# A change to a kernel

A Trainium2 kernel in raw Bass. Each change is traced through the code before it is run; then its result is given, and at the end why.

## The inputs

From the reference program:

~~~python
kernel_name = 'mk_rec_standalone_d1_rec_r8_f56a24'
_drawn_inputs = setup_inputs
def setup_inputs(seed: int=0):
    np.random.seed(seed)
    _w = jnp.asarray
    def _rec_inputs():
        import jax
        import jax.numpy as jnp
        _rk = jax.random.key(seed)
        r_users = jax.random.randint(jax.random.fold_in(_rk, 1), (1024,), 19, 49991, jnp.int32)
        return r_users
    r_users = _rec_inputs()
    def _L0_rec_setup():
        import jax, jax.numpy as jnp
        import numpy as np
        NUM_USERS = 6250
        NUM_ITEMS = 12500
        N_NODES = NUM_USERS + NUM_ITEMS
        NNZ = 250000
        LATENT = 64
        MINI = 16
        N_LAYERS = 3
        BATCH = 1024
        def _propagate(all_emb, rows, cols, vals):
            acc = all_emb
            x = all_emb
            for _ in range(N_LAYERS):
                x = jax.ops.segment_sum(vals[:, None] * x[cols], rows, num_segments=N_NODES)
                acc = acc + x
            return acc / (N_LAYERS + 1)
        def _upsample_nearest(x):
            idx = jnp.arange(LATENT) * MINI // LATENT
            return x[:, idx]
        key = jax.random.key(seed)
        ks = jax.random.split(key, 10)
        return {'emb_user': 0.1 * jax.random.normal(ks[0], (NUM_USERS, LATENT), jnp.float32), 'emb_item': 0.1 * jax.random.normal(ks[1], (NUM_ITEMS, LATENT), jnp.float32), 'bias_user': jnp.zeros((NUM_USERS, 1), jnp.float32), 'bias_item': jnp.zeros((NUM_ITEMS, 1), jnp.float32), 'mm_emb_user': 0.1 * jax.random.normal(ks[2], (NUM_USERS, MINI), jnp.float32), 'mm_emb_item': 0.1 * jax.random.normal(ks[3], (NUM_ITEMS, MINI), jnp.float32), 'graph_vals': jax.random.uniform(ks[4], (NNZ,), jnp.float32) / 32.0, 'users': jax.random.randint(ks[5], (BATCH,), 0, NUM_USERS, jnp.int32), 'graph_rows': jax.random.randint(ks[6], (NNZ,), 0, N_NODES, jnp.int32), 'graph_cols': jax.random.randint(ks[7], (NNZ,), 0, N_NODES, jnp.int32)}
    _L0_rec_all = _L0_rec_setup()
    _L0_rec_in = {k: v for k, v in _L0_rec_all.items() if k in ('emb_user', 'emb_item', 'bias_user', 'bias_item', 'mm_emb_user', 'mm_emb_item', 'graph_vals', 'graph_rows', 'graph_cols')}
    del _L0_rec_all
    return {'r_users': r_users, 'L0_rec_emb_user': _L0_rec_in['emb_user'], 'L0_rec_emb_item': _L0_rec_in['emb_item'], 'L0_rec_bias_user': _L0_rec_in['bias_user'], 'L0_rec_bias_item': _L0_rec_in['bias_item'], 'L0_rec_mm_emb_user': _L0_rec_in['mm_emb_user'], 'L0_rec_mm_emb_item': _L0_rec_in['mm_emb_item'], 'L0_rec_graph_vals': _L0_rec_in['graph_vals'], 'L0_rec_graph_rows': _L0_rec_in['graph_rows'], 'L0_rec_graph_cols': _L0_rec_in['graph_cols']}
def setup_inputs(seed=0):
    import zlib
    import numpy as np
    out = dict(_drawn_inputs(seed))
    spreads = {'L0_rec_bias_user': (0.0, 0.44), 'L0_rec_bias_item': (0.0, 0.1)}
    factors = {'L0_rec_emb_user': 8.0,
     'L0_rec_emb_item': 8.0,
     'L0_rec_mm_emb_user': 8.0,
     'L0_rec_mm_emb_item': 8.0,
     'L0_rec_graph_vals': 8.0}
    for name, (base, spread) in spreads.items():
        noise = np.random.default_rng([zlib.crc32(name.encode()), seed]).standard_normal(out[name].shape)
        drawn = base * np.exp(spread * noise) if base else spread * noise
        out[name] = jnp.asarray(drawn.astype(out[name].dtype))
    for name, factor in factors.items():
        out[name] = (out[name] * factor).astype(out[name].dtype)
    return out
~~~

## The kernel

This version passes the check below. Parts that the changes do not touch are left out, as marked.

~~~python
import itertools
from contextlib import ExitStack
import concourse.bass as bass
from concourse import mybir
FP32 = mybir.dt.float32
BF16 = mybir.dt.bfloat16
I32 = mybir.dt.int32
ALU = mybir.AluOpType
ACT = mybir.ActivationFunctionType
AX = mybir.AxisListType
P = 128
USERS, ITEMS, F, MINI = 6250, 12500, 64, 16
# ... lines 13 to 16 left out
TILES = -(-NODES // P)
LOG_N = 18
WIDE = (1 << LOG_N) // P
LOG_WIDE = LOG_N - 7
# ... lines 21 to 24 left out
SUPERS = -(-TILES // 2)
BLOCK = 4
CHUNK = P * BLOCK
RUNS = TILES + 2
PAD = BLOCK - 1
PER_SUPER = PAD * (RUNS - 1) + CHUNK - 1
# ... lines 31 to 34 left out
HALF = 64
ROWS_M = 3 * HALF
MWIDE = 16 * ROWS_M
CHUNKS_M = 4 * ROWS_M
SKIP = CHUNKS_M - REAL
CH0 = SKIP // 8 * 8
CHUNKS = CHUNKS_M - CH0
# ... lines 42 to 66 left out
WITHIN = {7: 0, 8: 1, 2: 2, 3: 3, 4: 4, 5: 5, 6: 6, 0: 7, 1: 8, 9: 9, 10: 10}
# ... lines 68 to 77 left out
PARTS = 3
XT = PARTS * F
NB = 500
MT = BATCH // P
# ... lines 82 to 88 stand in the diff
    user_rows = nc.dram_tensor("user_rows", [P * UTILES, F], FP32)
    out_v = out.rearrange("(p m) n -> p m n", m=MT)
    posts_flat = posts.rearrange("r w -> (r w)")
    with ExitStack() as ctx:
        def sb(name, shape, dt):
            return ctx.enter_context(nc.sbuf_tensor(name, shape, dt))
        def sem(name):
            return ctx.enter_context(nc.semaphore(name))
        store = sb("store", [P, (TILES + 1) * XT // 2], FP32)
        new = sb("new", [P, TILES * F], FP32)
        total = sb("total", [P, TILES * F], FP32)
        ring = sb("ring", [P, 10400], FP32)
        new3 = new[:, :].rearrange("p (t f) -> p t f", f=F)
        total3 = total[:, :].rearrange("p (t f) -> p t f", f=F)
        xparts = store[:, :].bitcast(BF16).rearrange("p (t x f) -> p t x f", x=PARTS, f=F)
        xflat = store[:, :].bitcast(BF16)
        keys = [store[:, b * MWIDE:(b + 1) * MWIDE] for b in range(2)]
        loads = [store[:, (2 + b) * MWIDE:(3 + b) * MWIDE] for b in range(2)]
        blank = store[:, 4 * MWIDE:4 * MWIDE + 4 * ROW]
# ... lines 108 to 110 left out
        hot_words = HG * (SUPERS + VALUES) // 2
        hots = [total[:, 2 * T + s * hot_words:2 * T + (s + 1) * hot_words].bitcast(BF16) for s in range(2)]
        col_b = total[:, 7028:7028 + T // 2].bitcast(BF16)
        row_b = total[:, 8008:8008 + T // 2].bitcast(BF16)
        mini = ring[:, 0:TILES * MINI].rearrange("p (t m) -> p t m", m=MINI)
        bits_a = ring[:, 2400:2400 + T].bitcast(I32)
        bits_b = ring[:, 4400:4400 + T].bitcast(I32)
        value_no = ring[:, 6400:6400 + VALUES * HG // 2].bitcast(BF16).rearrange("p (v c) -> p v c", c=HG)
        nom_i = ring[0:SUPERS, 7500:7650].bitcast(I32)
        each_i = ring[0:SUPERS, 7660:7660 + PER_SUPER].bitcast(I32)
        run_i = ring[0:SUPERS, 8620:8620 + PAD * (RUNS - 1)].bitcast(I32)
        edge_f = ring[0:1, 9100:9100 + B_EDGE]
        edge_i = ring[0:1, 9800:9800 + EXTRA].bitcast(I32)
        def table(a, n, rows_=SUPERS):
            return total[0:rows_, a:a + n]
        W = RUNS + 1
        cum, nom, start, taken = (table(a * 160, W) for a in range(4))
        start_i = table(640, W).bitcast(I32)
        incl, blocks, delta = (table(800 + a * 160, RUNS) for a in range(3))
        each, run_f, key_f = (table(1300 + a * 960, PER_SUPER) for a in range(3))
# ... lines 131 to 145 stand in the diff
        xt = [ring[:, 2048 + s * XT:2048 + (s + 1) * XT].bitcast(BF16) for s in range(4)]
        hot = [ring[:, 2816 + s * CHUNK:2816 + (s + 1) * CHUNK].bitcast(BF16).rearrange("p (k e) -> p k e", k=2) for s in range(4)]
# ... lines 148 to 161 stand in the diff
        pieces = [[ring[:, 4128 + (s * 3 + x) * 512:4128 + (s * 3 + x + 1) * 512].bitcast(BF16).rearrange("p (u w) -> p u w", w=2 * F)
                   for x in range(3)] for s in range(2)]
        spread = [ring[:, 7200 + s * 1024:7200 + (s + 1) * 1024].bitcast(BF16).rearrange("p (q l g) -> p q l g", q=2, g=8) for s in range(2)]
        lanes_t = [ring[:, 9248 + s * 8:9256 + s * 8].bitcast(BF16) for s in range(2)]
        rated = ring[:, 0:MT * NB].rearrange("p (m n) -> p m n", n=NB)
        flat = ring[:, 0:MT * NB]
        staging = ring[:, 4000:6048]
        u1, u2, u3, u12, u3b = (ring[:, 6048 + a * 512:6048 + (a + 1) * 512].bitcast(BF16) for a in range(5))
        who_emb = ring[:, 8608:9120].rearrange("p (m f) -> p m f", f=F)
        items_12 = xflat[:, 0:ITEMS]
        items_33 = xflat[:, ITEMS:2 * ITEMS]
        items_3b = new[:, :].bitcast(BF16)[:, 0:ITEMS]
# ... lines 174 to 178 left out
        iota_i = sb("iota_i", [P, RUNS], I32)
        iota_r = sb("iota_r", [P, RUNS], FP32)
        iota_l = sb("iota_l", [P, P], FP32)
        lane_i = sb("lane_i", [P, 1], I32)
        lane_f = sb("lane_f", [P, 3], FP32)
        late = sb("late", [P, 1], FP32)
        ident = sb("ident", [P, P], FP32)
        earlier = sb("earlier", [P, SUPERS], FP32)
        ones_f = sb("ones_f", [P, P], FP32)
        zeros = sb("zeros", [P, RUNS], FP32)
        wide_lane = sb("wide_lane", [P, P, 8], BF16)
        turn_i = sb("turn_i", [P, 8], I32)
        gray_i = sb("gray_i", [P, 1], I32)
        turn = sb("turn", [P, 8], FP32)
        back = sb("back", [P, 2], FP32)
        rank_i = sb("rank_i", [P, 2], I32)
        rank_f = sb("rank_f", [P, 2], FP32)
        edges = sb("edges", [P, 4], FP32)
        unit_no = sb("unit_no", [P, UCOLS], I32)
        unit_tile = sb("unit_tile", [P, UCOLS], FP32)
        unit_word = sb("unit_word", [P, UCOLS], I32)
        who = sb("who", [P, MT], I32)
# ... lines 201 to 214 stand in the diff
        s_blank = sem("s_blank")
        s_zeroed = sem("s_zeroed")
        s_rows = sem("s_rows")
        s_cols = sem("s_cols")
# ... lines 219 to 228 left out
        s_blocks = sem("s_blocks")
        s_perrow = sem("s_perrow")
        s_dkeys = sem("s_dkeys")
        s_dkout = sem("s_dkout")
# ... lines 233 to 239 stand in the diff
        s_load = sem("s_load")
        s_ahead = sem("s_ahead")
        s_lturn = sem("s_lturn")
        s_turned = sem("s_turned")
        s_novals = sem("s_novals")
        s_lanes = sem("s_lanes")
        s_lanesd = sem("s_lanesd")
# ... lines 247 to 250 left out
        s_x1 = sem("s_x1")
        s_xr = sem("s_xr")
        s_x2 = sem("s_x2")
        s_x3 = sem("s_x3")
# ... lines 255 to 268 stand in the diff
        s_msg = sem("s_msg")
        s_scat = [sem(f"s_scat{h}") for h in range(2)]
        s_got = [sem(f"s_got{s}") for s in range(2)]
        s_spread = sem("s_spread")
# ... lines 273 to 308 left out
        def pair(of, bit, way):
            at = WITHIN[bit] if way == 1 or bit < LOG_WIDE else bit - LOG_WIDE
# ... lines 311 to 325 left out
        def by_row(of, p):
            if p == 2 * HALF:
                return of[:, WIDE:MWIDE].rearrange("p (k o s) -> p s o k", o=2, s=HALF)
            s, n = (HALF + P0, HALF - P0) if p == P0 else (0, HALF)
            return of[:, 0:WIDE].rearrange("p (o k s) -> p s o k", o=2, s=P)[:, s:s + n, :, :]
        MSTEPS_HIGH = [16, 15, 14, 13, 12, 11, 10, 9]
        MSTEPS_LOW = [8, 7, 6, 5, 4, 3, 2, 1, 0]
# ... lines 333 to 352 left out
        AT_LOW = (AT_M2 + len(MSTEPS_LOW)) % 2
# ... lines 354 to 357 left out
        def _(sp):
# ... lines 359 to 365 left out
            for dst, ue, ie, s in ((new3, emb_u, emb_i, s_emb), (mini, mm_u, mm_i, s_mini)):
# ... lines 367 to 370 left out
                sp.dma_start(dst[0:I_LAST, TILES - 1, :], ie[I_FIRST + I_TILES * P:ITEMS, :]).then_inc(s, 16)
            sp.wait_ge(s_blank, 5)
            per = POSTS // P // 4
            posts_v = posts[0:POSTS, :].rearrange("(p k r) w -> p k (r w)", p=P, r=4)
            for a, b in ((0, per // 4), (per // 4, per // 2), (per // 2, 3 * per // 4), (3 * per // 4, per)):
                sp.dma_start(posts_v[:, a:b, :], blank.rearrange("p (o w) -> p o w", o=1).broadcast_to([P, b - a, 4 * ROW])).then_inc(s_zeroed, 16)
            sp.wait_ge(s_uword, 1)
# ... lines 378 to 385 stand in the diff
            sp.dma_start(dummies_d[0:1, B_LEN - EXTRA:B_LEN], edge_i).then_inc(s_dkout, 16)
            sp.wait_ge(s_dkout, 48)
            halves = dummies_d.rearrange("o (p h e) -> (o p) h e", h=2, e=1024)
            for h in range(2):
                sp.dma_start(b_raw.bitcast(I32)[h * HALF + B_FIRST:(h + 1) * HALF, :], halves[:, h, :]).then_inc(s_bload, 16)
# ... lines 391 to 393 left out
            sp.wait_ge(s_lanes, 1)
            by_row = lanes_d.rearrange("o (p e) -> (o p) e", e=WIDE)
            for a, b, s in ((0, HALF, HALF), (HALF, 2 * HALF, 0)):
# ... lines 397 to 404 stand in the diff
                sp.wait_ge(s_x3, (layer + 1) * SPLITS)
                with sp.Fori(0, BODIES) as i:
                    for h in range(2):
                        sp.wait_ge(s_hots, i * 8 + (done + h * 4 + 4))
# ... lines 409 to 421 stand in the diff
                    for s in range(2):
                        sp.wait_ge(s_p3, i * 4 + (layer * 2 * ITERS + 2 * s + 2))
                        sp.sem_inc(s_sppace, 1)
                        sp.wait_ge(s_spread, i * 2 + (layer * ITERS + s + 1))
                        sp.sem_inc(s_sppace, 1)
                        sp.dma_start(got[s], posts_flat[bass.ds(i * (2 * IU * UB * ROW) + s * IU * UB * ROW, IU * UB * ROW)].rearrange(
                            "(u p w) -> p u w", u=IU, w=HROW)).then_inc(s_got[s], 16)
            sp.wait_ge(s_tot, TOT_DONE)
            sp.dma_start(user_rows.rearrange("(p t) f -> p (t f)", p=P), total[:, 0:UTILES * F]).then_inc(s_urows, 16)
            sp.wait_ge(s_biasd, 48)
            sp.dma_start(items_3b[F:F + 3, :], bias_parts[:, :]).then_inc(s_biast, 16)
            with sp.Fori(0, ITEMS // NB) as j:
                for m in range(MT):
                    sp.wait_ge(s_sig, j * MT + (MT + m + 1))
                    sp.dma_start(out_v[:, m, bass.ds(j * NB, NB)], rated[:, m, :]).then_inc(s_out[m], 16)
            for m in range(MT):
                sp.wait_ge(s_out[m], 16 * (ITEMS // NB))
        @block.scalar
        def _(act):
# ... lines 441 to 443 left out
            act.dma_start(bias_f[:, :], bias_i.rearrange("(p n) -> p n", p=125)).then_inc(s_bias, 16)
            act.dma_start(who[:, :], users.rearrange("(p m) -> p m", m=MT)).then_inc(s_who, 16)
            steps = turns = at = 0
            def ahead():
# ... lines 448 to 454 left out
                nc.scalar.activation(loads[1 - at][:, 0:WIDE], loads[at][:, 0:WIDE], ACT.Copy).then_inc(s_ahead, 1)
# ... lines 456 to 461 left out
            for k, second_way, first_way in PASSES:
                if second_way:
                    bring()
                    turns, at = turns + 1, 1 - at
                    for j in second_way:
                        ahead()
                        steps, at = steps + 1, 1 - at
                    bring()
                    turns, at = turns + 1, 1 - at
                for j in first_way:
                    ahead()
                    steps, at = steps + 1, 1 - at
            act.wait_ge(s_load, SORT_STEPS)
            for b in range(4):
                act.wait_ge(s_turned, TN_M1 + 6 + b + 1)
                nc.scalar.activation(loads[AT_M1][:, b * 512:(b + 1) * 512], psum[:, 6 + b % 2, :], ACT.Copy).then_inc(s_lturn, 1)
            def ahead_m(n, at):
                act.wait_ge(s_load, n)
                nc.scalar.activation(loads[1 - at], loads[at], ACT.Copy).then_inc(s_ahead, 1)
# ... lines 481 to 486 left out
            for b in range(6):
                act.wait_ge(s_turned, TN_M2 + 6 + b + 1)
                nc.scalar.activation(loads[AT_M2][:, b * 512:(b + 1) * 512], psum[:, 6 + b % 2, :], ACT.Copy).then_inc(s_lturn, 1)
# ... lines 490 to 493 left out
            for b in range(6):
                act.wait_ge(s_turned, TN_M3 + 6 + b + 1)
                nc.scalar.activation(loads[AT_M3][:, b * 512:(b + 1) * 512], psum[:, 6 + b % 2, :], ACT.Copy).then_inc(s_lturn, 1)
# ... lines 497 to 506 left out
            for layer in range(LAYERS):
# ... lines 508 to 515 left out
                with act.Fori(0, BODIES) as i:
                    for n in range(8):
# ... lines 518 to 520 left out
                        act.wait_ge(s_sent, i * 8 + (done + n + 5))
# ... lines 522 to 570 left out
            act.sem_inc(s_sig, MT)
# ... lines 572 to 582 left out
        def _(pool):
            pool.iota(iota_i[:, :], pattern=[[1, RUNS]], base=0, channel_multiplier=0).then_inc(s_const, 1)
            pool.iota(lane_i[:, :], pattern=[[1, 1]], base=0, channel_multiplier=1).then_inc(s_const, 1)
            pool.iota(unit_no[:, :], pattern=[[1, UCOLS]], base=0, channel_multiplier=UCOLS).then_inc(s_const, 1)
            pool.iota(nom_i[:, 0:RUNS], pattern=[[PAD, RUNS]], base=0, channel_multiplier=PER_SUPER).then_inc(s_const, 1)
            pool.iota(nom_i[:, RUNS:RUNS + 1], pattern=[[1, 1]], base=PER_SUPER, channel_multiplier=PER_SUPER).then_inc(s_const, 1)
# ... lines 589 to 594 left out
            pool.iota(order_i, pattern=[[P, CHUNKS]], base=(CH0 - SKIP) * P, channel_multiplier=0).then_inc(s_orders, 1)
            pool.wait_ge(s_zeroed, 64)
            for layer in range(LAYERS):
# ... lines 598 to 601 left out
                with pool.Fori(0, BODIES) as i:
                    for n in range(8):
                        h, c = n // 4, n % 4
                        pool.wait_ge(s_msg, i * 8 + (done + n + 9))
                        pool.sem_inc(s_pace, 1)
# ... lines 607 to 609 left out
                with pool.Fori(0, ITERS // 2) as i:
                    for s in range(2):
                        it = layer * ITERS + s
                        for q in range(2):
# ... lines 614 to 617 left out
                            pool.tensor_tensor(less[s][:, u, :], got[s][:, u, 0:2 * F], pieces[s][0][:, u, :], ALU.subtract).then_inc(s_r1, 1)
                        for q in range(2):
                            u = slice(4 * q, 4 * q + 4)
                            pool.wait_ge(s_p2, i * 4 + (it * 2 + q + 1))
                            pool.tensor_tensor(pieces[s][2][:, u, :], less[s][:, u, :], pieces[s][1][:, u, :], ALU.subtract).then_inc(s_p3, 1)
            pool.wait_ge(s_whoidx, 1)
            for m in range(MT):
                pool.indirect_dma_start(
                    out=who_bias[:, m:m + 1], out_offset=None, in_=bias_u[:, :],
                    in_offset=bass.IndirectOffsetOnAxis(ap=who_i[:, 0, m:m + 1], axis=0)).then_inc(s_whobias, 16)
            pool.wait_ge(s_urows, 16)
            for m in range(MT):
                pool.indirect_dma_start(
                    out=who_emb[:, m, :], out_offset=None, in_=user_rows[:, :],
                    in_offset=bass.IndirectOffsetOnAxis(ap=who_i[:, 3, m:m + 1], axis=0)).then_inc(s_uemb, 16)
        @block.vector
        def _(dve):
            chain = [0]
            def link(ins):
                chain[0] += 1
                ins.then_inc(s_dve, 1)
                dve.wait_ge(s_dve, chain[0])
# ... lines 640 to 650 left out
            dve.sem_inc(s_blank, 1)
# ... lines 652 to 659 left out
            nc.vector.tensor_scalar(earlier[:, :], iota_l[:, 0:SUPERS], lane_f[:, 0:1], None, ALU.is_gt).then_inc(s_ready, 1)
# ... lines 661 to 680 left out
            def hot_group(i, s, first):
# ... lines 682 to 687 left out
                nc.vector.tensor_tensor(hots[s][:, split:split + VALUES * HG].rearrange("p (v c) -> p v c", c=HG), of[1].broadcast_to([P, VALUES, HG]),
                                        value_no[:, :, :], ALU.is_equal).then_inc(s_hot, 1)
# ... lines 690 to 695 left out
            key_i = keys[0].bitcast(I32)
# ... lines 697 to 711 left out
            nc.vector.tensor_tensor(new4, new4, small.broadcast_to([P, TILES * MINI, F // MINI]), ALU.add).then_inc(s_x0, 1)
# ... lines 713 to 721 left out
            dve.sem_inc(s_sums, 1)
# ... lines 723 to 732 left out
            link(nc.vector.tensor_tensor(taken[:, RUNS:W], taken[:, RUNS:W], late[0:SUPERS, :], ALU.add))
            nc.vector.tensor_scalar(blocks[:, 0:TILES], blocks[:, 0:TILES], 1.0 / BLOCK, None, ALU.mult).then_inc(s_blocks, 1)
            body = PAD * (RUNS - 1)
            nc.vector.tensor_tensor(key_f[:, 0:body].rearrange("p (r e) -> p r e", e=PAD),
                                    taken[:, 1:RUNS].rearrange("p (r o) -> p r o", o=1).broadcast_to([SUPERS, RUNS - 1, PAD]),
                                    each[:, 0:body].rearrange("p (r e) -> p r e", e=PAD), ALU.is_le)
            link(nc.vector.tensor_scalar(key_f[:, body:], each[:, body:], taken[:, RUNS:W], float(256 - (RUNS - 1)), ALU.is_ge, ALU.mult))
            nc.vector.tensor_tensor(key_f[:, 0:body], key_f[:, 0:body], run_f[:, 0:body], ALU.add)
            link(nc.vector.tensor_scalar(key_f[:, body:], key_f[:, body:], edges[0:SUPERS, 0:1], None, ALU.add))
# ... lines 742 to 746 left out
            link(nc.vector.tensor_scalar(units_i, per_tile, float(UB - 1), None, ALU.add))
            link(nc.vector.tensor_scalar(units_i, units_i, UB.bit_length() - 1, None, ALU.logical_shift_right))
            link(nc.vector.tensor_copy(units, units_i))
            link(nc.vector.tensor_tensor_scan(upto, units, zeros[:, 0:TILES], 0.0, ALU.add, ALU.add))
            link(nc.vector.tensor_tensor(base, upto, units, ALU.subtract))
            nc.vector.memset(delta, float(POSTS + (SKIP - CH0) * P))
# ... lines 753 to 758 stand in the diff
            link(nc.vector.tensor_reduce(unit_tile[:, :], below, AX.X, ALU.add))
            nc.vector.tensor_scalar(unit_word[:, :], unit_tile[:, :], float(TILES - 1), float(F),
                                    ALU.min, ALU.mult).then_inc(s_uword, 1)
            dve.wait_ge(s_who, 16)
            link(nc.vector.tensor_copy(who_f[:, 0, :], who[:, :]))
            link(nc.vector.tensor_scalar(who_f[:, 1, :], who_f[:, 0, :], 0.0, float(USERS), ALU.is_lt, ALU.mult))
            link(nc.vector.tensor_tensor(who_f[:, 2, :], who_f[:, 0, :], who_f[:, 1, :], ALU.add))
            link(nc.vector.tensor_scalar(who_i[:, 0, :], who_f[:, 2, :], 0.0, float(USERS - 1), ALU.max, ALU.min))
            nc.vector.tensor_scalar(who_i[:, 1, :], who_i[:, 0, :], P - 1, None, ALU.bitwise_and)
            link(nc.vector.tensor_scalar(who_i[:, 2, :], who_i[:, 0, :], 7, None, ALU.logical_shift_right))
            nc.vector.scalar_tensor_tensor(who_i[:, 3, :], who_i[:, 1, :], float(UTILES), who_i[:, 2, :],
                                           ALU.mult, ALU.add).then_inc(s_whoidx, 1)
            dve.wait_ge(s_bias, 16)
            link(nc.vector.tensor_copy(bias_p[:, 0, :], bias_f[:, :]))
            link(nc.vector.tensor_tensor(bias_r[:, :], bias_f[:, :], bias_p[:, 0, :], ALU.subtract))
            link(nc.vector.tensor_copy(bias_p[:, 1, :], bias_r[:, :]))
            nc.vector.tensor_tensor(bias_p[:, 2, :], bias_r[:, :], bias_p[:, 1, :], ALU.subtract).then_inc(s_biasp, 1)
            steps = turns = at = 0
            def flips(k):
                of = keys[at][:, 0:WIDE]
# ... lines 779 to 790 left out
                elif k < LOG_N:
                    nc.vector.tensor_scalar(of, of, turn[:, k - LOG_WIDE - 1:k - LOG_WIDE], None, ALU.mult).then_inc(s_flip, 1)
                else:
                    nc.vector.tensor_scalar(of, of, back[:, 1:2], None, ALU.mult).then_inc(s_flip, 1)
# ... lines 795 to 822 left out
            def bring():
                for b in range(4):
                    dve.wait_ge(s_turned, 8 * turns + b + 1)
                    nc.vector.tensor_copy(keys[1 - at][:, b * 512:(b + 1) * 512], psum[:, 4 + b, :]).then_inc(s_key, 1)
            dve.wait_ge(s_vals, 32)
            for k, second_way, first_way in PASSES:
# ... lines 829 to 831 left out
                if second_way:
                    bring()
                    turns, at = turns + 1, 1 - at
                    for j in second_way:
                        step(j, 2)
                        steps, at = steps + 1, 1 - at
                    bring()
                    turns, at = turns + 1, 1 - at
                for j in first_way:
                    step(j, 1)
                    steps, at = steps + 1, 1 - at
# ... lines 843 to 848 left out
            nc.vector.memset(loads[AT_M1][:, WIDE:MWIDE], 0.0).then_inc(s_novals, 1)
            for b in range(6):
                dve.wait_ge(s_turned, TN_M1 + b + 1)
                of, to = psum[:, 6 + b % 2, :], keys[AT_M1][:, b * 512:(b + 1) * 512]
                nc.vector.tensor_scalar(to, of, -1.0 if b < 4 else 1.0, None, ALU.mult).then_inc(s_key, 1)
# ... lines 854 to 866 left out
            def merge(n, j, way, keyed, at):
                low, high = merged(keys[at], j, way)
# ... lines 869 to 871 left out
                compare(n, keyed, low, high, *merged(keys[1 - at], j, way), mask)
                follow(n, n, *merged(loads[at], j, way), *merged(loads[1 - at], j, way), mask)
# ... lines 874 to 876 left out
            for b in range(6):
                dve.wait_ge(s_turned, TN_M2 + b + 1)
                nc.vector.tensor_copy(keys[AT_M2][:, b * 512:(b + 1) * 512], psum[:, 6 + b % 2, :]).then_inc(s_key, 1)
            for q, j in enumerate(MSTEPS_LOW):
                merge(n, j, 1, KEY_M2 + q, (AT_M2 + q) % 2)
# ... lines 882 to 888 stand in the diff
            dve.wait_ge(s_key, KEY_M3)
            dve.wait_ge(s_lturn, LT_M3)
# ... lines 891 to 897 stand in the diff
                to = slice((p - P0) * 16, (e - P0) * 16)
                of_rows = "p (s o k) -> p s o k"
                nc.vector.tensor_copy(flat_v[:, to].rearrange(of_rows, o=2, k=8), by_row(loads[AT_M3], p))
# ... lines 901 to 919 stand in the diff
            dve.sem_inc(s_add, 2 * IU)
            dve.sem_inc(s_p3, 4)
            dve.sem_inc(s_spread, 2)
            def keep_rest(layer, q):
# ... lines 924 to 927 left out
                nc.vector.tensor_tensor(rest[q % 2], new3[:, a:b, :], xparts[:, a:b, 0, :], ALU.subtract).then_inc(s_xr, 1)
                if layer == 0:
                    nc.vector.tensor_copy(total3[:, a:b, :], new3[:, a:b, :]).then_inc(s_taken, 1)
                else:
                    nc.vector.tensor_tensor(total3[:, a:b, :], total3[:, a:b, :], new3[:, a:b, :], ALU.add).then_inc(s_taken, 1)
            def third_part(layer, q):
                a, b = q * SPLIT, (q + 1) * SPLIT
                dve.wait_ge(s_x2, layer * SPLITS + q + 1)
                dve.wait_ge(s_xr, layer * SPLITS + q + 1)
# ... lines 937 to 943 stand in the diff
                        keep_rest(layer, q + 1)
                    third_part(layer, q)
                dve.wait_ge(s_x3, (layer + 1) * SPLITS)
                def send(i, first):
                    for h in range(2):
# ... lines 949 to 956 stand in the diff
                            nc.vector.tensor_copy(xt[c], xflat[:, bass.ds(at_x[c], 2 * XT)])
                            if c == 0:
                                dve.wait_ge(s_idx[h], i * 16 + (layer * BODIES + 1) * 16)
                            for k in range(2):
# ... lines 961 to 977 stand in the diff
                        else:
                            nc.vector.tensor_copy(dring[:, h, :], dest_m[:, bass.ds(i * 8 + h * 4, 4)])
                        nc.vector.tensor_copy(msg[:, h * 4:h * 4 + 4, :].rearrange("p s (a w) -> p s a w", w=HROW)[:, :, :, 2 * F:HROW],
                                              lanes_m[:, bass.ds(i * 8 + h * 4, 4), :].rearrange("p s (a e) -> p s a e", e=2))
                        nc.vector.tensor_copy(vring[:, h, :].rearrange("p (s e) -> p s e", e=BLOCK),
                                              vals_m[:, bass.ds(i * 8 + h * 4, 4), :]).then_inc(s_ringed, 1)
# ... lines 984 to 988 left out
                def spreads(i, s):
# ... lines 990 to 994 left out
                    for q in range(2):
                        last = nc.vector.tensor_tensor(spread[s][:, q, :, :], lanes_t[s][:, q * 8:q * 8 + 8].rearrange("p (o g) -> p o g", o=1).broadcast_to([P, P, 8]),
                                                       wide_lane[:, :, :], ALU.is_equal)
                    last.then_inc(s_spread, 1)
                def adds(i, s, at_u):
                    it = layer * ITERS + s
                    for u in range(IU):
# ... lines 1002 to 1005 left out
                        nc.vector.tensor_tensor(tile, tile, psum[:, 2 * s + u // 4, u % 4 * F:(u % 4 + 1) * F], ALU.add).then_inc(s_add, 1)
                with dve.Fori(0, ITERS // 2) as i:
                    _, at_u = nc.values_load_multi_w_load_instructions(
                        unit_off[0:1, bass.ds(i * (2 * IU), 2 * IU)], engines=(mybir.EngineType.DVE,), min_val=0,
                        max_val=(TILES - 1) * F, skip_runtime_bounds_check_because="the chip clamps each to (TILES - 1) * F above")
# ... lines 1011 to 1015 left out
            for a, b in PIECES:
                nc.vector.tensor_tensor(total[:, a * F:b * F], total[:, a * F:b * F], new[:, a * F:b * F],
                                        ALU.add).then_inc(s_tot, 1)
# ... lines 1019 to 1047 left out
            link(nc.vector.tensor_tensor(u3, urest, u2, ALU.subtract))
            nc.vector.tensor_copy(u3b[0:F, :], u3[0:F, :]).then_inc(s_u, 1)
        @block.tensor
        def _(pe):
            pe.wait_ge(s_ready, 1)
            pe.matmul(joint, ones_f[:, 0:SUPERS], zeros[:, 0:TILES], start=True, stop=True, skip_group_check=True)
            split = SUPERS * HG
# ... lines 1055 to 1060 left out
                        last = pe.matmul(joint, by_super[:, :, c], by_tile[:, 0:TILES, c], start=False, stop=True, skip_group_check=True)
                    last.then_inc(s_hotused, 1)
            pe.wait_ge(s_sums, 1)
            pe.matmul(above, earlier[0:SUPERS, :], incl[:, TILES - 1:TILES], start=True, stop=True).then_inc(s_above, 1)
# ... lines 1065 to 1070 stand in the diff
                for b in range(8):
                    of = (keys if b < 4 else loads)[at]
                    if b == 4:
                        pe.wait_ge(s_load, steps)
# ... lines 1075 to 1078 left out
                    for q in range(4):
                        last = pe.transpose(psum[:, 4 + b % 4, q * P:(q + 1) * P],
                                            of[:, (b * 4 + q) % 16 * P:((b * 4 + q) % 16 + 1) * P], ident[:, :])
                    last.then_inc(s_turned, 1)
            for k, second_way, first_way in PASSES:
                if second_way:
                    pe.wait_ge(s_flip, k - LOG_WIDE)
                    carry()
                    turns, at = turns + 1, 1 - at
                    for j in second_way:
                        steps, at = steps + 1, 1 - at
                    carry()
                    turns, at = turns + 1, 1 - at
                for j in first_way:
                    steps, at = steps + 1, 1 - at
# ... lines 1094 to 1119 left out
            for b in range(12):
# ... lines 1121 to 1123 left out
                for q in range(4):
                    last = pe.transpose(psum[:, 6 + b % 2, q * P:(q + 1) * P],
                                        flat_turn((keys if b < 6 else loads)[AT_HIGH], b % 6, q), ident[:, :])
                last.then_inc(s_turned, 1)
            pe.wait_ge(s_key, KEY_LOW)
            for b in range(12):
# ... lines 1130 to 1132 left out
                for q in range(4):
                    last = pe.transpose(psum[:, 6 + b % 2, q * P:(q + 1) * P],
                                        flat_turn((keys if b < 6 else loads)[AT_LOW], b % 6, q), ident[:, :])
                last.then_inc(s_turned, 1)
            for layer in range(LAYERS):
                done = layer * CHUNKS
                if layer:
                    pe.wait_ge(s_add, layer * UNITS + 2 * IU)
                else:
                    pe.wait_ge(s_lturn, LT_M3)
                    pe.wait_ge(s_decoded, 1)
# ... lines 1144 to 1151 stand in the diff
                                    last = pe.matmul(psum[:, n, b * F:(b + 1) * F], hot[c][:, k, b * P:(b + 1) * P],
                                                     xt[c][:, (k * PARTS + x) * F:(k * PARTS + x + 1) * F],
                                                     start=(k == 0 and x == 0), stop=(k == 1 and x == PARTS - 1))
                        last.then_inc(s_sent, 1)
                pe.wait_ge(s_msg, done + CHUNKS + 8)
                with pe.Fori(0, ITERS // 2) as i:
                    for s in range(2):
# ... lines 1159 to 1161 left out
                        for q in range(2):
                            pe.wait_ge(s_p3, i * 4 + (it * 2 + q + 5))
                            for u in range(4 * q, 4 * q + 4):
                                for e in range(2):
                                    g = 2 * u + e
                                    for x in range(PARTS):
                                        last = pe.matmul(psum[:, 2 * s + q, u % 4 * F:(u % 4 + 1) * F], spread[s][:, g // 8, :, g % 8],
                                                         pieces[s][x][:, u, e * F:(e + 1) * F],
                                                         start=(e == 0 and x == 0), stop=(e == 1 and x == PARTS - 1))
# ... lines 1171 to 1212 left out
        args.append(nc.dram_tensor(name, a.shape, _mybir.dt.from_np(a.dtype), kind="ExternalInput").ap())
# ... lines 1214 to 1217 left out
~~~

## The check

Each version is built for the chip and then run in the instruction-level simulator with its race detector on. The run must end, and the outputs must be finite and agree with the reference within bounds. A version can fail by a data race, a semaphore race, a deadlock, NaN or inf, wrong values, a read of memory that it has not written, or a refusal by the build. The simulator fills memory that was never written with NaN and refuses most reads of bytes that still belong to an earlier tile. The race detector takes semaphore waits and drains, with what follows from them, as order. Queue order serves between TensorE's matmuls and transposes, except in the row-tile case below; on another engine it does not order a compute instruction's write after an earlier compute instruction's read, whatever the distance. It also counts as data races, when nothing orders them, two engines on one PSUM bank and 32-partition quadrant, reads included; two matmuls from different row tiles of one tiling mode into one bank and quadrant; and two Pool instructions in which different Q7 cores both read or both write the same 16 partitions, the cores being counted from each operand's start partition. A wait on an engine's compute instruction covers its earlier compute instructions. Most reads of SBUF or PSUM bytes last written under another tensor's name are refused, padding included.

## Change 1, to the kernel above

~~~diff
--- before.py
+++ after.py
@@ -82,7 +82,7 @@
 def build(nc, users, emb_u, emb_i, bias_u, bias_i, mm_u, mm_i, vals, rows, cols, out):
     lanes_d = nc.dram_tensor("lanes_d", [1, CHUNKS_M * CHUNK], BF16)
     dummies_d = nc.dram_tensor("dummies_d", [1, B_LEN], I32)
-    delta_d = nc.dram_tensor("delta_d", [1, SUPERS * RUNS], FP32)
+    runs_d = nc.dram_tensor("runs_d", [1, CHUNKS_M * P], BF16)
     posts = nc.dram_tensor("posts", [POSTS + CHUNKS * P, ROW], FP32)
     bias_parts = nc.dram_tensor("bias_parts", [3, ITEMS], BF16)
     unit_map = nc.dram_tensor("unit_map", [P, UCOLS], I32)
@@ -131,15 +131,19 @@
         key_n = table(4200, PER_SUPER).bitcast(I32)
         units, upto, base = (table(5200 + a * 160, TILES, P) for a in range(3))
         units_i = table(5700, TILES, P).bitcast(I32)
+        drest = total[:, 5850:5850 + 2 * SUPERS].rearrange("p (k s) -> p k s", k=2)
         below = total[:, 6000:6000 + UCOLS * TILES // 2].bitcast(BF16).rearrange("p (j t) -> p j t", t=TILES)
         b_raw = ring[:, 0:1024]
         b_keys = ring[:, 1024:2048]
         bits_m = total[:, 0:MWIDE].bitcast(I32)
         lanes_b = total[:, MWIDE:MWIDE + MWIDE // 2].bitcast(BF16)
-        bits_l = total[:, 2 * MWIDE:3 * MWIDE].bitcast(I32)
+        bits_r = total[:, 2 * MWIDE:2 * MWIDE + MWIDE // BLOCK].bitcast(I32).rearrange("p (c l) -> p c l", l=P)
+        runs_b = total[:, 4608:4608 + MWIDE // BLOCK // 2].bitcast(BF16)
         vals_m = sb("vals_m", [P, CHUNKS, BLOCK], FP32)
         lanes_m = sb("lanes_m", [P, CHUNKS, BLOCK], FP32)
         dest_m = sb("dest_m", [P, CHUNKS], I32)
+        dparts = sb("dparts", [P, SUPERS, 2, PARTS], BF16)
+        dflat = dparts[:, :, :, :].rearrange("p s k x -> p (s k x)")
         super_x = sb("super_x", [1, CHUNKS], I32)
         unit_off = sb("unit_off", [1, P * UCOLS], I32)
         idx = [ring[:, h * 1024:(h + 1) * 1024].bitcast(BF16) for h in range(2)]
@@ -148,14 +152,12 @@
         msg = ring[:, 4864:4864 + 8 * ROW].rearrange("p (s w) -> p s w", w=ROW)
         vring = ring[:, 6944:6976].rearrange("p (h e) -> p h e", h=2)
         dring = ring[:, 6976:6984].bitcast(I32).rearrange("p (h e) -> p h e", h=2)
-        drows = ring[:, 6984:6984 + 4 * RUNS].rearrange("p (s r) -> p s r", r=RUNS)
-        picked = ring[:, 9040:9040 + 4 * RUNS].rearrange("p (s r) -> p s r", r=RUNS)
+        runs_r = [ring[:, 6984 + h * 256:6984 + (h + 1) * 256].bitcast(BF16) for h in range(2)]
+        rhot = [ring[:, a:a + 512].bitcast(BF16).rearrange("p (k e) -> p k e", k=2) for a in (7764, 9040)]
         found = ring[:, 7740:7748].rearrange("p (h e) -> p h e", h=2)
-        rring = ring[:, 7756:7764].rearrange("p (h e) -> p h e", h=2)
-        run_m = ring[:, 7764:7764 + CHUNKS]
         order_m = ring[:, 8400:8400 + CHUNKS]
         order_i = ring[:, 9040:9040 + CHUNKS].bitcast(I32)
-        super_r = ring[0:1, 9680:9680 + CHUNKS].bitcast(I32)
+        super_d = ring[0:1, 9680:9680 + CHUNKS].bitcast(I32)
         rest = [ring[:, s * SPLIT * F:(s + 1) * SPLIT * F].rearrange("p (t f) -> p t f", f=F) for s in range(2)]
         got = [ring[:, s * IU * HROW:(s + 1) * IU * HROW].rearrange("p (u w) -> p u w", w=HROW) for s in range(2)]
         less = [ring[:, 2080 + s * 1024:2080 + (s + 1) * 1024].rearrange("p (u w) -> p u w", w=2 * F) for s in range(2)]
@@ -201,14 +203,15 @@
         who_f = sb("who_f", [P, 4, MT], FP32)
         who_i = sb("who_i", [P, 4, MT], I32)
         who_bias = sb("who_bias", [P, MT], FP32)
-        bias_f = sb("bias_f", [125, ITEMS // 125], FP32)
-        bias_r = sb("bias_r", [125, ITEMS // 125], FP32)
+        bias_f = ring[0:125, 10160:10160 + ITEMS // 125]
+        bias_r = ring[0:125, 10260:10260 + ITEMS // 125]
         bias_p = sb("bias_p", [125, 3, ITEMS // 125], BF16)
         psum = ctx.enter_context(nc.psum_tensor("psum", [P, 8, 512], FP32))
         joint = psum[0:SUPERS, 0, 0:TILES]
         above = psum[0:SUPERS, 1, 0:1]
         ahead_p = psum[0:SUPERS, 2, 0:TILES]
         per_tile = psum[:, 3, 0:TILES]
+        dturn = [psum[:, 4, 0:SUPERS], psum[0:RUNS - P, 5, 0:SUPERS]]
         masks = [psum[:, 2 * b:2 * b + 2, :].rearrange("p a c -> p (a c)").bitcast(I32) for b in range(2)]
         mmasks = [psum[:, 3 * b:3 * b + 3, :].rearrange("p a c -> p (a c)").bitcast(I32) for b in range(2)]
         s_const = sem("s_const")
@@ -233,7 +236,8 @@
         s_bload = sem("s_bload")
         s_bkeys = sem("s_bkeys")
         s_delta = sem("s_delta")
-        s_deltad = sem("s_deltad")
+        s_dturn = sem("s_dturn")
+        s_dparts = sem("s_dparts")
         s_key = sem("s_key")
         s_flip = sem("s_flip")
         s_mask = sem("s_mask")
@@ -255,14 +259,14 @@
         s_taken = sem("s_taken")
         s_clean = sem("s_clean")
         s_idx = [sem(f"s_idx{h}") for h in range(2)]
-        s_drow = [sem(f"s_drow{c}") for c in range(4)]
-        s_rring = sem("s_rring")
+        s_drow = [sem(f"s_drow{h}") for h in range(2)]
+        s_rhot = sem("s_rhot")
+        s_found = sem("s_found")
         s_placing = sem("s_placing")
         s_orders = sem("s_orders")
         s_lane = sem("s_lane")
         s_pace = sem("s_pace")
         s_sppace = sem("s_sppace")
-        s_drused = sem("s_drused")
         s_ringed = sem("s_ringed")
         s_hots = sem("s_hots")
         s_sent = sem("s_sent")
@@ -378,8 +382,6 @@
             sp.dma_start(unit_map[:, :], unit_word[:, :]).then_inc(s_umap, 16)
             sp.wait_ge(s_umap, 16)
             sp.dma_start(unit_off[0:1, :], unit_map.rearrange("(o p) j -> o (p j)", o=1)).then_inc(s_uoff, 16)
-            sp.wait_ge(s_delta, 1)
-            sp.dma_start(delta_d.rearrange("o (c r) -> (o c) r", r=RUNS), delta).then_inc(s_deltad, 16)
             sp.wait_ge(s_dkeys, 2)
             sp.dma_start(dummies_d[0:1, 0:B_EDGE], edge_f.bitcast(I32)).then_inc(s_dkout, 16)
             sp.dma_start(dummies_d[0:1, B_EDGE:B_EDGE + SUPERS * PER_SUPER].rearrange("o (c e) -> (o c) e", e=PER_SUPER), key_n).then_inc(s_dkout, 16)
@@ -397,8 +399,12 @@
                 sp.dma_start(by_row[a:b, :], lanes_b[s:s + HALF, 0:WIDE]).then_inc(s_lanesd, 16)
             for h in range(2):
                 sp.dma_start(by_row[P:ROWS_M, h * 1024:(h + 1) * 1024], lanes_b[h * HALF:(h + 1) * HALF, WIDE:MWIDE]).then_inc(s_lanesd, 16)
-            sp.wait_ge(s_lanesd, 64)
-            sp.wait_ge(s_deltad, 16)
+            by_run = runs_d.rearrange("o (p e) -> (o p) e", e=CHUNK)
+            for a, b, s in ((0, HALF, HALF), (HALF, 2 * HALF, 0)):
+                sp.dma_start(by_run[a:b, :], runs_b[s:s + HALF, 0:CHUNK]).then_inc(s_lanesd, 16)
+            for h in range(2):
+                sp.dma_start(by_run[P:ROWS_M, h * 256:(h + 1) * 256], runs_b[h * HALF:(h + 1) * HALF, CHUNK:CHUNK + 256]).then_inc(s_lanesd, 16)
+            sp.wait_ge(s_lanesd, 128)
             sp.wait_ge(s_decoded, 1)
             for layer in range(LAYERS):
                 done = layer * CHUNKS
@@ -409,13 +415,9 @@
                         sp.sem_inc(s_sppace, 1)
                         sp.dma_start(idx[h], lanes_d[0:1, bass.ds(i * (8 * CHUNK) + (CH0 + h * 4) * CHUNK, 4 * CHUNK)].broadcast_to([P, 4 * CHUNK])).then_inc(s_idx[h], 16)
                         if layer == 0:
-                            _, at = nc.values_load_multi_w_load_instructions(
-                                super_r[0:1, bass.ds(i * 8 + h * 4, 4)], engines=(mybir.EngineType.SP,), min_val=0,
-                                max_val=(SUPERS - 1) * RUNS, skip_runtime_bounds_check_because="the chip clamps each above")
-                            for c in range(4):
-                                sp.wait_ge(s_drused, i * 8 + (h * 4 + c + 1))
-                                sp.sem_inc(s_sppace, 1)
-                                sp.dma_start(drows[:, c, :], delta_d[0:1, bass.ds(at[c], RUNS)].broadcast_to([P, RUNS])).then_inc(s_drow[c], 16)
+                            sp.wait_ge(s_rhot, i * 2 + (h + 1))
+                            sp.sem_inc(s_sppace, 1)
+                            sp.dma_start(runs_r[h], runs_d[0:1, bass.ds(i * (8 * P) + (CH0 + h * 4) * P, 4 * P)].broadcast_to([P, 4 * P])).then_inc(s_drow[h], 16)
                 for h in range(2):
                     sp.wait_ge(s_scat[h], 64 * BODIES * (layer + 1))
                 with sp.Fori(0, ITERS // 2) as i:
@@ -753,6 +755,19 @@
             link(nc.vector.scalar_tensor_tensor(blocks[:, 0:TILES], base[0:SUPERS, :], float(UB), ahead_p, ALU.mult, ALU.add))
             link(nc.vector.scalar_tensor_tensor(delta[:, 1:TILES + 1], start[:, 1:TILES + 1], -1.0 / BLOCK, blocks[:, 0:TILES], ALU.mult, ALU.add))
             dve.sem_inc(s_delta, 1)
+            link(nc.vector.memset(dflat, 0.0))
+            dve.wait_ge(s_dturn, 1)
+            for k, rows_k in ((0, P), (1, RUNS - P)):
+                nc.vector.tensor_copy(dparts[0:rows_k, :, k, 0], dturn[k]).then_inc(s_dparts, 1)
+            dve.wait_ge(s_dparts, 2)
+            for k, rows_k in ((0, P), (1, RUNS - P)):
+                nc.vector.tensor_tensor(drest[0:rows_k, k, :], dturn[k], dparts[0:rows_k, :, k, 0], ALU.subtract).then_inc(s_dparts, 1)
+            dve.wait_ge(s_dparts, 4)
+            for k, rows_k in ((0, P), (1, RUNS - P)):
+                nc.vector.tensor_copy(dparts[0:rows_k, :, k, 1], drest[0:rows_k, k, :]).then_inc(s_dparts, 1)
+            dve.wait_ge(s_dparts, 6)
+            for k, rows_k in ((0, P), (1, RUNS - P)):
+                nc.vector.tensor_tensor(dparts[0:rows_k, :, k, 2], drest[0:rows_k, k, :], dparts[0:rows_k, :, k, 1], ALU.subtract).then_inc(s_dparts, 1)
             n_b = unit_no[:, :].rearrange("p (j o) -> p j o", o=1).broadcast_to([P, UCOLS, TILES])
             u_b = upto.rearrange("p (o t) -> p o t", o=1).broadcast_to([P, UCOLS, TILES])
             link(nc.vector.tensor_tensor(below, u_b, n_b, ALU.is_le))
@@ -882,7 +897,10 @@
                 n += 1
             dve.wait_ge(s_key, KEY_LOW)
             link(nc.vector.tensor_scalar(bits_m, keys[AT_LOW].bitcast(I32), 7, 255, ALU.logical_shift_right, ALU.bitwise_and))
-            nc.vector.tensor_copy(lanes_b, bits_m).then_inc(s_lanes, 1)
+            nc.vector.tensor_copy(lanes_b, bits_m)
+            link(nc.vector.tensor_scalar(bits_r, keys[AT_LOW].bitcast(I32).rearrange("p (c b l) -> p c b l", b=BLOCK, l=P)[:, :, 0, :],
+                                         15, 255, ALU.logical_shift_right, ALU.bitwise_and))
+            nc.vector.tensor_copy(runs_b.rearrange("p (c l) -> p c l", l=P), bits_r).then_inc(s_lanes, 1)
             for b in range(6):
                 dve.wait_ge(s_turned, TN_M3 + b + 1)
                 nc.vector.tensor_copy(keys[AT_M3][:, b * 512:(b + 1) * 512], psum[:, 6 + b % 2, :]).then_inc(s_key, 1)
@@ -891,7 +909,6 @@
             dve.wait_ge(s_lanes, 1)
             key_i, other_i = keys[AT_M3].bitcast(I32), keys[1 - AT_M3].bitcast(I32)
             link(nc.vector.tensor_scalar(bits_m, key_i, P - 1, None, ALU.bitwise_and))
-            nc.vector.tensor_scalar(bits_l, key_i, 15, 255, ALU.logical_shift_right, ALU.bitwise_and)
             link(nc.vector.tensor_scalar(other_i, key_i, 23, 255, ALU.logical_shift_right, ALU.bitwise_and))
             flat_v, flat_l = (of[:, :, :].rearrange("p c b -> p (c b)") for of in (vals_m, lanes_m))
             for p, e, s in PIECE_P:
@@ -901,19 +918,19 @@
                 nc.vector.tensor_copy(flat_l[:, to].rearrange(of_rows, o=2, k=8), by_row(bits_m, p))
                 to = slice((p - P0) * 4, (e - P0) * 4)
                 firsts = slice(0, 8, 4)
-                nc.vector.tensor_copy(run_m[:, to].rearrange(of_rows, o=2, k=2), by_row(bits_l, p)[:, :, :, firsts])
                 last = nc.vector.tensor_copy(order_m[0:1, to].rearrange(of_rows, o=2, k=2), by_row(other_i, p)[0:1, :, :, firsts])
             link(last)
             link(nc.vector.tensor_scalar(order_m[0:1, :], order_m[0:1, :], 1.0, 0.0, ALU.subtract, ALU.max))
             link(nc.vector.tensor_scalar(order_m[0:1, :], order_m[0:1, :], float(SUPERS - 1), None, ALU.min))
             nc.vector.tensor_scalar(super_x[:, :], order_m[0:1, :], float(2 * XT), None, ALU.mult)
-            link(nc.vector.tensor_scalar(super_r, order_m[0:1, :], float(RUNS), None, ALU.mult))
+            link(nc.vector.tensor_scalar(super_d, order_m[0:1, :], float(2 * PARTS), None, ALU.mult))
             dve.wait_ge(s_orders, 1)
             nc.vector.tensor_scalar(order_m, order_i, rank_f[:, 0:1], None, ALU.add)
             nc.vector.memset(xparts[:, TILES, :, :], 0.0).then_inc(s_decoded, 1)
             dve.wait_ge(s_uoff, 16)
             dve.sem_inc(s_hots, 8)
-            dve.sem_inc(s_drused, 4)
+            dve.sem_inc(s_rhot, 2)
+            dve.sem_inc(s_found, 2)
             dve.sem_inc(s_sent, 4)
             dve.sem_inc(s_msg, 8)
             dve.sem_inc(s_unit, 4)
@@ -937,7 +954,7 @@
                 nc.vector.tensor_tensor(xparts[:, a:b, 2, :], rest[q % 2], xparts[:, a:b, 1, :], ALU.subtract).then_inc(s_x3, 1)
             for layer in range(LAYERS):
                 done = layer * CHUNKS
-                dve.wait_ge(s_lanesd, 64)
+                dve.wait_ge(s_lanesd, 128)
                 keep_rest(layer, 0)
                 for q in range(SPLITS):
                     if q + 1 < SPLITS:
@@ -949,8 +966,6 @@
                         _, at_x = nc.values_load_multi_w_load_instructions(
                             super_x[0:1, bass.ds(i * 8 + h * 4, 4)], engines=(mybir.EngineType.DVE,), min_val=0,
                             max_val=(SUPERS - 1) * 2 * XT, skip_runtime_bounds_check_because="the chip clamps each above")
-                        if layer == 0:
-                            nc.vector.tensor_copy(rring[:, h, :], run_m[:, bass.ds(i * 8 + h * 4, 4)]).then_inc(s_rring, 1)
                         for c in range(4):
                             n = h * 4 + c
                             dve.wait_ge(s_sent, i * 8 + (done + n + 1))
@@ -961,17 +976,18 @@
                                 last = nc.vector.tensor_scalar(hot[c][:, k, :], idx[h][:, c * CHUNK:(c + 1) * CHUNK],
                                                                lane_f[:, k:k + 1], None, ALU.is_equal)
                             last.then_inc(s_hots, 1)
-                            if layer == 0:
-                                dve.wait_ge(s_drow[c], i * 32 + (h + 1) * 16)
-                                if c == 0:
-                                    dve.wait_ge(s_rring, i * 2 + (h + 1))
-                                nc.vector.scalar_tensor_tensor(picked[:, c, :], iota_r[:, :], rring[:, h, c:c + 1], drows[:, c, :],
-                                                               ALU.is_equal, ALU.mult, accum_out=found[:, h, c:c + 1]).then_inc(s_drused, 1)
+                            if layer == 0 and c == 0:
+                                dve.wait_ge(s_drow[h], i * 16 + 16)
+                                for k in range(2):
+                                    last = nc.vector.tensor_scalar(rhot[h][:, k, :], runs_r[h], lane_f[:, k:k + 1], None, ALU.is_equal)
+                                last.then_inc(s_rhot, 1)
                         dve.wait_ge(s_msg, i * 8 + (done + h * 4 + 4))
                         if not first:
                             dve.wait_ge(s_scat[h], i * 64 + layer * BODIES * 64)
                         if layer == 0:
-                            dve.wait_ge(s_drused, i * 8 + (h * 4 + 8))
+                            nc.vector.tensor_reduce(found[:, h, :], psum[:, h * 4, 256:256 + 4 * PARTS].rearrange("p (c x) -> p c x", x=PARTS),
+                                                    AX.X, ALU.add).then_inc(s_found, 1)
+                            dve.wait_ge(s_found, i * 2 + (h + 3))
                             nc.vector.tensor_tensor(dring[:, h, :], found[:, h, :], order_m[:, bass.ds(i * 8 + h * 4, 4)], ALU.add).then_inc(s_placing, 1)
                             dve.wait_ge(s_placing, i * 2 + (h + 1))
                             nc.vector.tensor_copy(dest_m[:, bass.ds(i * 8 + h * 4, 4)], dring[:, h, :])
@@ -1065,6 +1081,9 @@
             pe.wait_ge(s_blocks, 1)
             pe.matmul(ahead_p, earlier[0:SUPERS, :], blocks[:, 0:TILES], start=True, stop=True)
             pe.matmul(per_tile, ones_f[0:SUPERS, :], blocks[:, 0:TILES], start=True, stop=True).then_inc(s_perrow, 1)
+            pe.wait_ge(s_delta, 1)
+            pe.transpose(dturn[0], delta[:, 0:P], ident[0:SUPERS, 0:SUPERS])
+            pe.transpose(dturn[1], delta[:, P:RUNS], ident[0:SUPERS, 0:SUPERS]).then_inc(s_dturn, 1)
             steps = turns = at = 0
             def carry():
                 pe.wait_ge(s_key, steps + 4 * turns)
@@ -1144,8 +1163,20 @@
                 with pe.Fori(0, BODIES) as i:
                     for n in range(8):
                         c = n % 4
+                        if layer == 0 and c == 0:
+                            h = n // 4
+                            _, at_d = nc.values_load_multi_w_load_instructions(
+                                super_d[0:1, bass.ds(i * 8 + h * 4, 4)], engines=(mybir.EngineType.PE,), min_val=0,
+                                max_val=(SUPERS - 1) * 2 * PARTS, skip_runtime_bounds_check_because="the chip clamps each above")
+                            pe.wait_ge(s_rhot, i * 2 + (h + 3))
+                            pe.wait_ge(s_found, i * 2 + (h + 1))
                         pe.wait_ge(s_hots, i * 8 + (done + n + 9))
                         pe.wait_ge(s_msg, i * 8 + (done + n + 1))
+                        if layer == 0 and c == 0:
+                            for m in range(4):
+                                for k in range(2):
+                                    pe.matmul(psum[:, n, 256 + m * PARTS:256 + (m + 1) * PARTS], rhot[h][:, k, m * P:(m + 1) * P],
+                                              dflat[:, bass.ds(at_d[m] + k * PARTS, PARTS)], start=(k == 0), stop=(k == 1))
                         for b in range(BLOCK):
                             for k in range(2):
                                 for x in range(PARTS):
~~~

### Trace

1. Hunks in order.
   - `delta_d` becomes DRAM `runs_d` [1, CHUNKS_M*P] BF16.
   - New `drest` (in total), `bits_r` and `runs_b` (in total) and `dparts`, 74*2*3*2 = 888 bytes.
   - `runs_r` at ring 6984..7496, `rhot` at 7764..8276 and 9040..9552, and `super_d` replace `drows`, `picked`, `rring`, `run_m` and `super_r`.
   - `bias_f` and `bias_r` move to ring 10160..10360. `dturn` uses PSUM banks 4 and 5.
   - Semaphores: `s_deltad`, `s_rring` and `s_drused` go; `s_dturn`, `s_dparts`, `s_rhot` and `s_found` come; `s_drow` goes from 4 to 2.
   - SP stores `runs_b` and loads `runs_r[h]`. DVE builds the three parts of delta, then `rhot`, then reduces PSUM bank h*4, columns 256..268, into `found`. PE makes two transposes, and in layer 0 eight run matmuls ahead of each half's first unit.

2. Sizes: TILES 147, SUPERS 74, RUNS 149, PER_SUPER 955, CHUNKS_M 768. 250000 + 74*955 = 320670, which rounds up to 627 chunks of 512 with 354 over. If REAL is 627, then SKIP = 141, CH0 = 136 and CHUNKS = 632. REAL is on a left-out line, so this is an inference. Under it, an EXTRA of 354 ends `edge_i` at 10154, below `bias_f` at 10160.

3. Does `super_d` at 9680..10312 hit the bias bytes? On partition 0 it does. The bias reads come on DVE long before `super_d` is written, with many `link` waits on DVE between, and such a wait covers earlier instructions. All are under the name ring, so no foreign-name read arises.

4. `dparts`: `link(nc.vector.memset(dflat, 0.0))` fills every row. DVE then waits `s_dturn` 1, and `s_dparts` reaches 2, 4 and 6 between the dependent pairs. Rows 21..127 of k = 1 stay zero, so a dot over all 128 rows is finite. The last pair, 7 and 8, has no direct PE wait, but PE later waits on `s_rhot` from DVE, which covers earlier DVE work.

5. `runs_b`: 768 bf16 values per partition at total 4608..4992. `bits_r` occupies 6144..6912, and `lanes_b` occupies 3072..4608, so the three are disjoint. `bits_r` is linked before `runs_b` reads it. `s_lanes` comes on the last copy, which also covers the `lanes_b` copy. SP adds four DMAs, so `s_lanesd` ends at 8*16 = 128, matching both waits.

6. SP load of `runs_r[h]`: `s_rhot` starts at 2, and the wait is 2i+h+1. At (0,0) the wait is 1 and at (0,1) it is 2, so both pass. At (1,0) it is 3, met after `rhot` of (0,0) has read the slot. At a middle trip i = 40, h = 1, it is 82 = 2 + 80, so everything through (39,1) is done. DVE waits `s_drow[h]` at 16i+16, one DMA per body. Both close.

7. `rhot[h]` reuse: DVE writes it at c = 0 after `dve.wait_ge(s_sent, i * 8 + (done + n + 1))`. `s_sent` begins at 4, so after unit g it is 5+g. At i = 1, h = 0 the value is 9, hence units through 4 have finished, and unit 0 with its run matmuls is among them. The slot is free. PE reads it after `s_rhot` 2i+h+3, which is exactly the current build.

8. PE writing bank 4h at columns 256..268: it waits `s_found` 2i+h+1 (base 2), so the reduce of (i-1,h) has finished. It also waits `s_msg` 8i+n+1 (base 8), so ACT has evacuated the same bank's previous unit. PE's side of the reuse is guarded.

9. The other direction: what makes DVE's reduce follow PE's run matmuls of the same (i,h)? The printed order in `send` is: four trips over c, then `dve.wait_ge(s_msg, i * 8 + (done + h * 4 + 4))`, then `s_scat[h]` when not first, then `tensor_reduce(found[:, h, :], psum[:, h * 4, 256:...])`.
   - The largest `s_sent` wait is at n = 4h+3: 8i+4h+4. That covers g = 8i+4h-1, the unit before the run matmuls.
   - `s_msg` starts at 8, so 8i+4h+4 covers g = 8i+4h-5, the previous body's half.
   - Pool's wait `i * 8 + (done + n + 9)` confirms the base of 8, and ACT's `i * 8 + (done + n + 5)` confirms the base of 4 on `s_sent`.
   - `s_scat[h]` waits for earlier bodies' scatters only.

10. First trip: i = 0, h = 0. `s_sent` waits are 1..4, all met by the initial 4, and `s_msg` wait 4 is met by the initial 8. DVE can issue the reduce of bank 0 straight after its fourth hot build. PE, meanwhile, is released by `s_rhot` 3 and `s_hots` 9 and writes bank 0: eight run matmuls, then 24 unit matmuls (4*2*3) into columns 0..256. No semaphore from PE lies between. At i = 0, h = 1 the largest wait is 8, covering unit 3, while the run matmuls for bank 4 stand in front of unit 4. The middle and last bodies have the same distance of one unit short.

11. Could `s_found` close it? `dve.wait_ge(s_found, i * 2 + (h + 3))` comes after the reduce and is raised by the reduce itself. It orders only DVE's own `found`. The old code's `s_drused` wait likewise guarded a DVE product, and DVE had no need of PE's current unit there. The new read needs one, and no printed line supplies it. The whole of `send` up to this read is printed.

12. Consequence: DVE reads bank 0 unordered with TensorE writes to the same bytes, bank and quadrants. The Trainium skill's PSUM page says the hardware does not arbitrate such a pair: it raises `PSUM_COLLISION`, and readers mostly get wrong data. If the read came first, in the first body it would take stale sort-mask words as destinations.

13. Remaining places. Semaphores: net one fewer. SBUF: 888 bytes for `dparts` against 800 freed, +88; the total rests on left-out sizes. PE's dynamic moving slice `dflat[:, bass.ds(at_d[m] + k * PARTS, PARTS)]` stays in range, with top 73*6+3+3 = 444. `dturn[1]` has 21 partitions from 0, and its operands match.

14. Ranking: a small space refusal risk cannot be summed. The missing wait of DVE on PE is certain on every schedule and is met in the first body of layer 0, before any output is compared. The forecast is a data race on the PSUM bank between the run matmuls and the reduce.

Verdict before the run: it fails with a data race (chance of passing: 4 in 100).

### Result

The version failed with a data race.

~~~text
PsumBankConflict: PSUM bank conflict (core 0): PE WRITE(psum) and the earlier DVE READ(psum) both use PSUM bank 0, partitions 0-31, and nothing orders them: the earlier instruction is DVE instruction #1506 and engine PE is only synchronized with DVE instructions through #1496.
Prior Instruction I-4407 : DVE TensorReduce wait:S[s_msg]>=4 out=[dt.float32@ring_set+7740:[[10400, 128], [1, 4]]] in=[dt.float32@psum_set+256:[[4096, 128], [3, 4], [1, 3]]] op=AluOpType.add axis=AxisListType.X  update:S[s_found]++1
Current Instruction I-6707 :  PE Matmult out=[dt.float32@psum_set+256:[[4096, 128], [1, 3]]] in=[dt.bfloat16@dparts_set:R[PE_tmp_6705][[444, 128], [1, 3]], dt.bfloat16@ring_set+15528:[[20800, 128], [1, 128]]] start_tensor_calc=True stop_tensor_calc=False tile_size=(128, 128) tile_position=(0, 0) 
~~~

## Trying a fix

Steps 9 to 11 found it. I-4407 is the first body's `tensor_reduce` of bank 0, waiting only `s_msg` 4; I-6707 is a run matmul into those columns. The reduce needs PE's unit 8i+4h finished: base 4 plus that unit makes `s_sent` 8i+4h+5.

~~~diff
--- before.py
+++ after.py
@@ -986,4 +986,5 @@
                             dve.wait_ge(s_scat[h], i * 64 + layer * BODIES * 64)
                         if layer == 0:
+                            dve.wait_ge(s_sent, i * 8 + (done + h * 4 + 5))
                             nc.vector.tensor_reduce(found[:, h, :], psum[:, h * 4, 256:256 + 4 * PARTS].rearrange("p (c x) -> p c x", x=PARTS),
                                                     AX.X, ALU.add).then_inc(s_found, 1)
~~~

The wait covers the run matmuls and the unit matmuls behind them in bank 4h. It should not deadlock: that unit needs `s_rhot`, `s_hots`, the previous body's `s_found` and older `s_msg`, all raised before it. Waiting for the unit's own `s_msg` would risk a cycle, since ACT likely waits `s_ringed`, raised after the reduce. The remaining risk is ACT reading the bank beside the reduce, if its left-out wait sits elsewhere. Chance of passing: 82 in 100.

The patched version passed the check.

The run confirms that, with `s_sent` at 8i+4h+5 awaited, no race is reported; it was not run on a chip. The patch cures the fault: DVE cannot start the reduce before that unit, whose matmuls write the same bank, has ended. That ACT awaits `s_ringed` was guessed from left-out lines. No other printed place needs mending.

## Why change 1 failed

The deciding rule is the check's: two engines on one PSUM bank and quadrant must be ordered, reads included. Before the change these lines were safe because `found` was built from `drows` and `iota_r`, both in SBUF. DVE read no PSUM there and needed nothing from PE's current unit. On a chip the fault does harm, by the collision named in step 12; even a read that came wholly before the writes would take stale words (not run).

The trace in hindsight. The forecast was right. Steps 9 and 10 decided it: the waits on `s_sent` reach at most 8i+4h+4, one short of what the reduce needs. The result agrees with step 11 that `s_found` does not order the reduce after PE. Step 2's REAL of 627 and step 13's space total rested on left-out lines; the build succeeded, so no space refusal occurred. The trace did not ask whether ACT's evacuation reads the same bank beside the reduce. ACT's lines there are partly left out; the patched version raised no such conflict, and no second fault showed.

To carry over. When a consumer engine newly reads PSUM that TensorE fills in the same loop trip, work out which unit each existing wait covers, initial increments included, and require that a wait, directly or through what follows from it, orders the read after those very matmuls, and that every other matmul on that bank and quadrant is ordered before or after the read.
